# A change to a kernel

A Trainium2 kernel in Tile for eight cores. Each change is traced through the code before it is run; then its result is given, and at the end why.

## The reference

~~~python
import numpy as np
import jax
import jax.numpy as jnp
def _softmax(x, axis=-1):
    return jax.nn.softmax(x, axis=axis)
def _gelu(x):
    return jax.nn.gelu(x, approximate=True)
def _silu(x):
    return jax.nn.silu(x)
def _sigmoid(x):
    return jax.nn.sigmoid(x)
def _layernorm(x, axis=-1, eps=1e-05):
    m = jnp.mean(x, axis=axis, keepdims=True)
    v = jnp.var(x, axis=axis, keepdims=True)
    return (x - m) / jnp.sqrt(v + eps)
def _scatter_add(tgt, idx, src, axis=0):
    return tgt.at[idx].add(src)
def _segment_sum(src, seg, n):
    return jax.ops.segment_sum(src, seg, n)
kernel_name = 'mk_flamingo_gated_d1_seqx_r8_244991'
def setup_float32(seed: int=0):
    np.random.seed(seed)
    _w = jnp.asarray
    def _rec_inputs():
        import jax
        import jax.numpy as jnp
        _rk = jax.random.key(0)
        x = 7.22e-05 + 1 * jax.random.normal(jax.random.fold_in(_rk, 1), (2, 512, 128), jnp.float32)
        _lenS = 512 - jax.random.randint(jax.random.fold_in(_rk, 7), (2,), 0, max(1, 512 // 4) + 1, jnp.int32)
        _lenS2 = 154 - jax.random.randint(jax.random.fold_in(_rk, 8), (2,), 0, max(1, 154 // 4) + 1, jnp.int32)
        _ctx_768P = jax.random.normal(jax.random.fold_in(_rk, 11), (2, 16, 96), jnp.float32)
        _ctx_768c = jax.random.dirichlet(jax.random.fold_in(_rk, 511), 0.3 * jnp.ones((16,), jnp.float32), (2, 154))
        _ctx_768t = jnp.einsum('bsk,bkd->bsd', _ctx_768c, _ctx_768P)
        _ctx_768t = _ctx_768t * jax.lax.rsqrt(jnp.mean(jnp.square(_ctx_768t)) + 1e-12) * 0.953939
        ctx_768 = -0.000191848 + 0.999787 * (_ctx_768t + 0.3 * jax.random.normal(jax.random.fold_in(_rk, 611), (2, 154, 96), jnp.float32))
        _g = jax.random.normal(jax.random.fold_in(_rk, 9001), (2, 1), jnp.float32)
        _g = jnp.sign(_g) * jnp.maximum(jnp.abs(_g), 1.0) + (_g == 0) * 1.0
        g_xattn = _g[0]
        g_ffn = _g[1]
        return (x, ctx_768, g_xattn, g_ffn)
    x, ctx_768, g_xattn, g_ffn = _rec_inputs()
    def _L0_xattn_setup():
        import jax, jax.numpy as jnp
        import numpy as np
        NUM_HEADS = 16
        CLAMP = 10000.0
        key = jax.random.key(0)
        ks = jax.random.split(key, 8)
        B, Nq, Nkv, Cq, Ckv = (4, 256, 256, 128, 96)
        s_q = 1.0 / np.sqrt(Cq)
        s_kv = 1.0 / np.sqrt(Ckv)
        return {'query': jax.random.normal(ks[0], (B, Nq, Cq), jnp.float32), 'key_value': jax.random.normal(ks[1], (B, Nkv, Ckv), jnp.float32), 'Wq': jax.random.normal(ks[2], (Cq, Cq), jnp.float32) * s_q, 'bq': jnp.zeros((Cq,), jnp.float32), 'Wk': jax.random.normal(ks[3], (Ckv, Cq), jnp.float32) * s_kv, 'bk': jnp.zeros((Cq,), jnp.float32), 'Wv': jax.random.normal(ks[4], (Ckv, Cq), jnp.float32) * s_kv, 'bv': jnp.zeros((Cq,), jnp.float32), 'Wo': jax.random.normal(ks[5], (Cq, Cq), jnp.float32) * s_q, 'bo': jnp.zeros((Cq,), jnp.float32)}
    _L0_xattn_all = _L0_xattn_setup()
    _L0_xattn_in = {k: v for k, v in _L0_xattn_all.items() if k in ('Wq', 'bq', 'Wk', 'bk', 'Wv', 'bv', 'Wo', 'bo')}
    del _L0_xattn_all
    def _L0_ffn_setup():
        import jax, jax.numpy as jnp
        import numpy as np
        NUM_EXPERTS = 8
        N_EMBD = 128
        D_FF = 4 * N_EMBD
        B, S = (4, 256)
        key = jax.random.key(0)
        ks = jax.random.split(key, 6)
        x = jax.random.normal(ks[0], (B, S, N_EMBD), dtype=jnp.float32)
        gate_w = jax.random.normal(ks[1], (N_EMBD, NUM_EXPERTS), dtype=jnp.float32) * 0.02
        w1 = jax.random.normal(ks[2], (NUM_EXPERTS, N_EMBD, D_FF), dtype=jnp.float32) * 0.02
        b1 = jnp.zeros((NUM_EXPERTS, D_FF), dtype=jnp.float32)
        w2 = jax.random.normal(ks[3], (NUM_EXPERTS, D_FF, N_EMBD), dtype=jnp.float32) * 0.02
        b2 = jnp.zeros((NUM_EXPERTS, N_EMBD), dtype=jnp.float32)
        return {'x': x, 'gate_w': gate_w, 'w1': w1, 'b1': b1, 'w2': w2, 'b2': b2}
    _L0_ffn_all = _L0_ffn_setup()
    _L0_ffn_in = {k: v for k, v in _L0_ffn_all.items() if k in ('gate_w', 'w1', 'b1', 'w2', 'b2')}
    del _L0_ffn_all
    return {'x': x, 'ctx_768': ctx_768, 'g_xattn': g_xattn, 'g_ffn': g_ffn, 'L0_xattn_Wq': _L0_xattn_in['Wq'], 'L0_xattn_bq': _L0_xattn_in['bq'], 'L0_xattn_Wk': _L0_xattn_in['Wk'], 'L0_xattn_bk': _L0_xattn_in['bk'], 'L0_xattn_Wv': _L0_xattn_in['Wv'], 'L0_xattn_bv': _L0_xattn_in['bv'], 'L0_xattn_Wo': _L0_xattn_in['Wo'], 'L0_xattn_bo': _L0_xattn_in['bo'], 'L0_ffn_gate_w': _L0_ffn_in['gate_w'], 'L0_ffn_w1': _L0_ffn_in['w1'], 'L0_ffn_b1': _L0_ffn_in['b1'], 'L0_ffn_w2': _L0_ffn_in['w2'], 'L0_ffn_b2': _L0_ffn_in['b2']}
def reference_float32(x, ctx_768, g_xattn, g_ffn, L0_xattn_Wq, L0_xattn_bq, L0_xattn_Wk, L0_xattn_bk, L0_xattn_Wv, L0_xattn_bv, L0_xattn_Wo, L0_xattn_bo, L0_ffn_gate_w, L0_ffn_w1, L0_ffn_b1, L0_ffn_w2, L0_ffn_b2):
    import jax
    import jax.numpy as jnp
    def _L0_xattn_ref(query, key_value, Wq, bq, Wk, bk, Wv, bv, Wo, bo):
        import jax, jax.numpy as jnp
        import numpy as np
        NUM_HEADS = 16
        CLAMP = 10000.0
        B, Nq, Cq = query.shape
        Nkv = key_value.shape[1]
        H = NUM_HEADS
        D = Cq // H
        scale = D ** (-0.5)
        q = (query @ Wq + bq).reshape(B, Nq, H, D).transpose(0, 2, 1, 3)
        k = (key_value @ Wk + bk).reshape(B, Nkv, H, D).transpose(0, 2, 1, 3)
        v = (key_value @ Wv + bv).reshape(B, Nkv, H, D).transpose(0, 2, 1, 3)
        attn = jnp.einsum('bhqd,bhkd->bhqk', q, k) * scale
        attn = jnp.clip(attn, -CLAMP, CLAMP)
        attn = jax.nn.softmax(attn, axis=-1)
        attn = jnp.where(jnp.any(jnp.isnan(attn)), jnp.asarray(1.0 / Nkv, attn.dtype), attn)
        x = jnp.einsum('bhqk,bhkd->bqhd', attn, v).reshape(B, Nq, Cq)
        return x @ Wo + bo
    def _L0_ffn_ref(x, gate_w, w1, b1, w2, b2):
        import jax, jax.numpy as jnp
        import numpy as np
        NUM_EXPERTS = 8
        N_EMBD = 128
        D_FF = 4 * N_EMBD
        B, S = (4, 256)
        Bb, Ss, D = x.shape
        x_flat = x.reshape(-1, D)
        router_logits = x_flat @ gate_w
        router_probs = jax.nn.softmax(router_logits, axis=-1)
        expert_idx = jnp.argmax(router_probs, axis=-1)
        expert_w = jnp.take_along_axis(router_probs, expert_idx[:, None], axis=1)[:, 0]
        out = jnp.zeros_like(x_flat)
        for e in range(NUM_EXPERTS):
            h = jax.nn.gelu(x_flat @ w1[e] + b1[e], approximate=False)
            y = h @ w2[e] + b2[e]
            sel = expert_idx == e
            out = out + jnp.where(sel, expert_w, 0.0)[:, None] * y
        return out.reshape(Bb, Ss, D)
    x = x + jnp.tanh(g_xattn[0]) * _L0_xattn_ref(_layernorm(x, axis=-1), ctx_768, L0_xattn_Wq, L0_xattn_bq, L0_xattn_Wk, L0_xattn_bk, L0_xattn_Wv, L0_xattn_bv, L0_xattn_Wo, L0_xattn_bo)
    x = x + jnp.tanh(g_ffn[0]) * _L0_ffn_ref(_layernorm(x, axis=-1), L0_ffn_gate_w, L0_ffn_w1, L0_ffn_b1, L0_ffn_w2, L0_ffn_b2)
    return x
_drawn_inputs = setup_float32
def setup_float32(seed=0):
    import zlib
    import numpy as np
    out = dict(_drawn_inputs(seed))
    spreads = {'L0_xattn_bq': (0.0, 0.492),
     'L0_xattn_bk': (0.0, 0.8),
     'L0_xattn_bv': (0.0, 0.1),
     'L0_xattn_bo': (0.0, 0.1),
     'L0_ffn_b1': (0.0, 0.8),
     'L0_ffn_b2': (0.0, 0.52)}
    factors = {'L0_ffn_gate_w': 3.443, 'L0_ffn_w1': 6.788, 'L0_ffn_w2': 6.158}
    for name, (base, spread) in spreads.items():
        noise = np.random.default_rng([zlib.crc32(name.encode()), seed]).standard_normal(out[name].shape)
        drawn = base * np.exp(spread * noise) if base else spread * noise
        out[name] = jnp.asarray(drawn.astype(out[name].dtype))
    for name, factor in factors.items():
        out[name] = (out[name] * factor).astype(out[name].dtype)
    return out
def setup_inputs():
    return {k: jnp.asarray(v).astype(jnp.bfloat16) for k, v in setup_float32(0).items()}
def reference(**inputs):
    out = reference_float32(**{k: v.astype(jnp.float32) for k, v in inputs.items()})
    return jax.tree.map(lambda v: v.astype(jnp.bfloat16), out)
~~~

## The kernel

This version passes the check below.

~~~python
from concourse import mybir
BF = mybir.dt.bfloat16
F16 = mybir.dt.float16
F32 = mybir.dt.float32
AF = mybir.ActivationFunctionType
OP = mybir.AluOpType
AX = mybir.AxisListType
ET = mybir.EngineType
def input_shard_spec():
    return {
        "x": ("core_a", ("core_b", "hbm"), None),
        "ctx_768": ("core_a", None, None),
    }
def kernel(tc, ins, outs):
    nc = tc.nc
    out = outs[0]
    pe, dve, act, pool, sp = nc.tensor, nc.vector, nc.scalar, nc.gpsimd, nc.sync
    with tc.sbuf_pool(name="sb", bufs=1) as sb, tc.psum_pool(name="ps", bufs=1) as ps:
        def S(shape, dt, name):
            return sb.tile(shape, dt, name=name)
        def P(shape, dt, name, bank):
            return ps.tile(shape, dt, name=name, offset=bank * 2048)
        ident = S([128, 128], BF, "ident")
        onesb = S([128, 128], BF, "onesb")
        cmat = S([128, 128], BF, "cmat")
        x_s = S([128, 128], BF, "x_s")
        c_s = S([77, 192], BF, "c_s")
        wk = S([97, 128], BF, "wk")
        wv = S([97, 128], BF, "wv")
        wq = S([128, 128], BF, "wq")
        wo = S([128, 128], BF, "wo")
        bq = S([128, 1], BF, "bq")
        bqf = S([128, 1], F32, "bqf")
        bo = S([128, 1], BF, "bo")
        gw = S([128, 8], BF, "gw")
        g2 = S([128, 2], BF, "g2")
        w1 = S([128, 8, 512], BF, "w1")
        w2 = S([128, 8, 4, 128], BF, "w2")
        b1z = S([128, 512], BF, "b1z")
        b2z = S([128, 128], BF, "b2z")
        eps = S([128, 1], F32, "eps")
        cT = S([97, 256], BF, "cT")
        Vm = S([128, 4, 160], F16, "Vm")
        Vr = S([128, 544], F16, "Vr")
        OM = S([128, 160], F16, "OM")
        OR = S([128, 544], F16, "OR")
        ohP = S([128, 4, 32], F16, "ohP")
        mask = S([128, 4], F32, "mask")
        w1_d = ins["L0_ffn_w1"].rearrange("e d h -> d e h")
        w2_d = ins["L0_ffn_w2"].rearrange("e (p c) d -> p e (c d)", c=4)
        Km = [S([128, 128], F16, f"Km{j}") for j in range(4)]
        Pm = [S([128, 4, 128], BF, f"Pm{j}") for j in range(5)]
        sc = float(8 ** -0.5)
        M = S([128, 264], F16, "M")
        KmR = S([128, 4, 32], F16, "KmR")
        with tc.manual_schedule(engines={ET.PE, ET.Activation, ET.DVE, ET.Pool, ET.SP}):
            act.preload_act_table_set("natural_log_exp_and_others")
            dve.memset(onesb[:], 1.0)
            sp.dma_start(out=x_s[:], in_=ins["x"][0, :, :])
            sp.dma_start(out=wq[:], in_=ins["L0_xattn_Wq"][:, :])
            sp.dma_start(out=c_s[:], in_=ins["ctx_768"][0, :, :].rearrange("(p t) d -> p (t d)", t=2))
            sp.dma_start(out=wk[0:96, :], in_=ins["L0_xattn_Wk"][:, :])
            sp.dma_start(out=bq[:], in_=ins["L0_xattn_bq"][:].unsqueeze(1))
            sp.dma_start(out=wv[0:96, :], in_=ins["L0_xattn_Wv"][:, :])
            sp.dma_start(out=g2[:, 0:1], in_=ins["g_xattn"][:].unsqueeze(0).to_broadcast([128, 1]))
            sp.dma_start(out=g2[:, 1:2], in_=ins["g_ffn"][:].unsqueeze(0).to_broadcast([128, 1]))
            sp.dma_start(out=wo[:], in_=ins["L0_xattn_Wo"][:, :])
            pool.affine_select(ident[:], onesb[:], pattern=[[-1, 128]], compare_op=OP.is_equal, fill=0.0, base=0, channel_multiplier=1)
            pool.dma_start(out=wk[96:97, :], in_=ins["L0_xattn_bk"][:].unsqueeze(0))
            pool.dma_start(out=wv[96:97, :], in_=ins["L0_xattn_bv"][:].unsqueeze(0))
            pool.memset(b1z[:], -1e30)
            pool.dma_start(out=gw[:], in_=ins["L0_ffn_gate_w"][:, :])
            pool.dma_start(out=bo[:], in_=ins["L0_xattn_bo"][:].unsqueeze(1))
            for g in range(4):
                (sp, pool)[g % 2].dma_start(out=b1z[34 * g : 34 * g + 2, :], in_=ins["L0_ffn_b1"][2 * g : 2 * g + 2, :])
            pool.dma_start(out=b2z[0:8, :], in_=ins["L0_ffn_b2"][:, :])
            pool.memset(OR[:], 0.0)
            for g in range(4):
                pool.memset(OR[32 * g : 32 * g + 26, :].rearrange("p (c f) -> p c f", f=136)[:, :, 32 * g : 32 * g + 8], 1.0)
            pool.memset(ohP[:], 0.0)
            for i in range(4):
                e = slice(2 * i, 2 * i + 2)
                sp.dma_start(out=w1[:, e, :], in_=w1_d[:, e, :])
                sp.dma_start(out=w2[:, e, :, :].rearrange("p e c d -> p e (c d)"), in_=w2_d[:, e, :])
            dve.memset(eps[:], 1e-5)
            dve.memset(cT[:], 0.0)
            dve.memset(cT[96:97, 0:128], 1.0)
            dve.memset(cT[96:97, 128:256].rearrange("p (g k) -> p g k", g=4)[:, :, 0:26], 1.0)
            dve.memset(Vm[:], 0.0)
            dve.memset(OM[:], 0.0)
            dve.memset(OM[:].rearrange("p (j f) -> p j f", f=40)[:, :, 0:8], 1.0)
            dve.memset(Vr[:], 0.0)
            dve.tensor_reduce(mask[:], ident[:].rearrange("p (q j d) -> p j q d", q=4, j=4), AX.XY, OP.add)
            act.activation(cmat[:], ident[:], AF.Copy, bias=-1.0 / 128)
            act.activation(M[:, 0:128], ident[:], AF.Copy, bias=-1.0 / 128)
            act.activation(M[:, 136:264], ident[:], AF.Copy)
            def dummy(k, t):
                for _ in range(k):
                    pe.matmul(t, lhsT=onesb[:], rhs=onesb[:])
            p_R = P([128, 4, 128], F32, "p_R", 4)
            p_d = p_R[:, 0, :]
            dummy(14, p_d)
            p_xT = P([128, 128], BF, "p_xT", 0)
            pe.transpose(p_xT[:], x_s[:], ident[:])
            st1 = S([128, 6], F32, "st1")
            ag1 = S([128, 2], F32, "ag1")
            dve.bn_stats(st1[:], x_s[:])
            dve.bn_aggr(ag1[:], st1[:])
            xT = S([128, 128], BF, "xT")
            dummy(2, p_d)
            act.activation(xT[:], p_xT[:], AF.Copy)
            p_cs = P([128, 128], F32, "p_cs", 3)
            pe.matmul(p_cs[:], lhsT=onesb[:], rhs=wq[:])
            ln1 = S([128, 1], F32, "ln1")
            rs1 = S([128, 1], F32, "rs1")
            act.activation(ln1[:], ag1[:, 1:2], AF.Ln, bias=eps[:])
            ncs = S([128, 128], F32, "ncs")
            act.activation(ncs[:], p_cs[:], AF.Copy, scale=-1.0)
            act.activation(rs1[:], ln1[:], AF.Exp, scale=-0.5)
            p_XW = P([128, 128], F32, "p_XW", 2)
            dummy(1, p_d)
            pe.matmul(p_XW[:], lhsT=xT[:], rhs=wq[:])
            p_cT = P([96, 160], BF, "p_cT", 1)
            pe.transpose(p_cT[:, 0:77], c_s[:, 0:96], ident[0:77, 0:77])
            pe.transpose(p_cT[:, 80:157], c_s[:, 96:192], ident[0:77, 0:77])
            XW = S([128, 128], F16, "XW")
            dve.scalar_tensor_tensor(XW[:], ncs[:], ag1[:, 0:1], p_XW[:], OP.mult, OP.add)
            dg1 = S([128, 128], F16, "dg1")
            dve.tensor_scalar(dg1[:], ident[:], rs1[:], None, OP.mult)
            cTv = p_cT[:].rearrange("p (t k) -> p t k", t=2)
            act.activation(cT[0:96, 0:128].rearrange("p (t k) -> p t k", t=2), cTv[:, :, 0:64], AF.Copy)
            act.activation(
                cT[0:96, 128:256].rearrange("p (g k) -> p g k", g=4)[:, :, 0:26].rearrange("p g (t k) -> p g t k", t=2),
                cTv[:, :, 64:77].unsqueeze(1).to_broadcast([96, 4, 2, 13]),
                AF.Copy,
            )
            p_Q = P([128, 128], F32, "p_Q", 5)
            p_K = P([128, 160], F32, "p_K", 7)
            dummy(5, p_d)
            pe.matmul(p_K[:, 0:128], lhsT=wk[:], rhs=cT[:, 0:128], skip_group_check=True)
            pe.matmul(p_Q[:], lhsT=XW[:], rhs=dg1[:])
            pe.matmul(p_K[:, 128:160], lhsT=wk[:], rhs=cT[:, 128:160], skip_group_check=True)
            act.activation(bqf[:], bq[:], AF.Copy)
            QT = S([128, 128], F16, "QT")
            act.activation(QT[:], p_Q[:], AF.Identity, bias=bqf[:])
            for j in range(2):
                dve.tensor_scalar(Km[j][:], p_K[:, 0:128], mask[:, j : j + 1], None, OP.mult)
            p_V = P([128, 256], F32, "p_V", 6)
            dummy(2, p_d)
            pe.matmul(p_V[:, 0:128], lhsT=cT[:, 0:128], rhs=wv[:])
            pe.matmul(p_V[:, 128:256], lhsT=cT[:, 128:256], rhs=wv[:])
            p_S = P([128, 4, 512], F32, "p_S", 0)
            def scores(j0):
                for j in (j0, j0 + 1):
                    for q in range(4):
                        s = slice(32 * q, 32 * q + 32)
                        pe.matmul(p_S[:, q, 128 * j : 128 * j + 128], lhsT=Km[j][s, 0:128], rhs=QT[s, :])
            p_O = P([128, 128], F32, "p_O", 5)
            p_Z = P([128, 128], F32, "p_Z", 6)
            def exp(j):
                if j < 4:
                    act.activation(Pm[j][:], p_S[:, :, 128 * j : 128 * j + 128], AF.Exp, scale=sc)
                else:
                    act.activation(Pm[4][:], p_R[:], AF.Exp, scale=sc)
            def values(j):
                if j < 4:
                    kw = dict(start=j == 0, stop=j == 3, skip_group_check=True)
                    for q in range(4):
                        s = slice(32 * q, 32 * q + 32)
                        pe.matmul(p_Z[s, :], lhsT=OM[:, 32 * j : 32 * j + 32], rhs=Pm[j][:, q, :], **kw)
                    for q in range(4):
                        s = slice(32 * q, 32 * q + 32)
                        pe.matmul(p_O[s, :], lhsT=Vm[:, q, 32 * j : 32 * j + 32], rhs=Pm[j][:, q, :], **kw)
                else:
                    kw = dict(start=False, stop=False, skip_group_check=True)
                    for c in range(4):
                        pe.matmul(p_Z[:], lhsT=OR[:, 128 * c : 128 * c + 128], rhs=Pm[4][:, c, :], **kw)
                        pe.matmul(p_O[:], lhsT=Vr[:, 128 * c : 128 * c + 128], rhs=Pm[4][:, c, :], **kw)
            ga = S([128, 2], F32, "ga")
            gsn = S([128, 2], F32, "gsn")
            gt = S([128, 2], F32, "gt")
            ge = S([128, 2], F32, "ge")
            gd = S([128, 2], F32, "gd")
            gr = S([128, 2], F32, "gr")
            gn = S([128, 2], F32, "gn")
            woT = S([128, 128], BF, "woT")
            WoM = S([128, 264], F16, "WoM")
            boM = S([1, 264], F16, "boM")
            dummy(2, p_d)
            scores(0)
            exp(0)
            dve.tensor_copy(
                Vm[:].rearrange("p q (j f) -> p q j f", f=40)[:, :, :, 0:8],
                p_V[:, 0:128].rearrange("p (q j d) -> p q j d", q=4, j=4),
            )
            dve.scalar_tensor_tensor(
                KmR[:],
                p_K[:, 128:160].unsqueeze(1).to_broadcast([128, 4, 32]),
                1.0,
                mask[:].unsqueeze(2).to_broadcast([128, 4, 32]),
                OP.mult,
                OP.mult,
            )
            for j in range(2, 4):
                dve.tensor_scalar(Km[j][:], p_K[:, 0:128], mask[:, j : j + 1], None, OP.mult)
            for c in range(4):
                for g in range(4):
                    s = slice(32 * g, 32 * g + 32)
                    pe.matmul(p_R[s, c, :], lhsT=KmR[s, c, :], rhs=QT[s, :], tile_position=(32 * g, 32 * g))
            exp(1)
            for g in range(4):
                s = slice(32 * g, 32 * g + 32)
                o = Vr[s, :].rearrange("p (c f) -> p c f", f=136)[:, :, 32 * g : 32 * g + 8]
                i = p_V[s, 128 + 32 * g : 160 + 32 * g].rearrange("p (c d) -> p c d", c=4)
                dve.tensor_copy(o, i)
            p_oT = P([128, 128], BF, "p_oT", 7)
            pe.transpose(p_oT[:], wo[:], ident[:])
            dve.tensor_copy(woT[:], p_oT[:])
            dve.scalar_tensor_tensor(ga[:], g2[:], -1.0, g2[:], OP.mult, OP.max)
            dve.tensor_scalar(gsn[:], g2[:], 0.0, 2.0, OP.is_ge, OP.mult)
            values(0)
            p_g = P([128, 8], F32, "p_g", 7)
            pe.matmul(p_g[:], lhsT=cmat[:], rhs=gw[:])
            dve.tensor_scalar(M[:, 128:136], p_g[:], 0.5, None, OP.mult)
            exp(4)
            act.activation(ge[:], ga[:], AF.Exp, scale=-2.0)
            scores(2)
            values(1)
            exp(2)
            dve.tensor_scalar(gd[:], ge[:], 1.0, None, OP.add)
            dve.tensor_scalar(gn[:], ge[:], -1.0, 1.0, OP.mult, OP.add)
            dve.reciprocal(gr[:], gd[:])
            dve.scalar_tensor_tensor(gn[:], gsn[:], -1.0, gn[:], OP.add, OP.mult)
            dve.tensor_tensor(gt[:], gn[:], gr[:], OP.mult)
            p_wm = P([128, 264], F32, "p_wm", 7)
            pe.matmul(p_wm[:], lhsT=woT[:], rhs=M[:])
            dve.tensor_scalar(WoM[:], p_wm[:], gt[:, 0:1], None, OP.mult)
            p_bo = P([1, 264], F32, "p_bo", 4)
            pe.matmul(p_bo[:], lhsT=bo[:], rhs=M[:])
            dve.tensor_scalar(boM[:], p_bo[:], gt[0:1, 0:1], None, OP.mult)
            values(4)
            exp(3)
            values(2)
            p_h = [P([128, 4, 128], F32, f"p_h{i}", i) for i in range(4)]
            p_d = p_h[3][:, 0, :]
            values(3)
            lnZ = S([128, 128], F32, "lnZ")
            rZ = S([128, 128], F32, "rZ")
            oT = S([128, 128], F16, "oT")
            act.activation(lnZ[:], p_Z[:], AF.Ln)
            act.activation(rZ[:], lnZ[:], AF.Exp, scale=-1.0)
            dve.tensor_tensor(oT[:], p_O[:], rZ[:], OP.mult)
            p_C = P([128, 128], F32, "p_C", 7)
            p_X = P([128, 136], F32, "p_X", 4)
            for t, c in ((p_C, slice(0, 128)), (p_X, slice(128, 264))):
                pe.matmul(t[:], lhsT=xT[:], rhs=M[:, c], start=True, stop=False)
                pe.matmul(t[:], lhsT=onesb[0:1, :], rhs=boM[:, c], start=False, stop=False)
            dummy(6, p_d)
            for t, c in ((p_C, slice(0, 128)), (p_X, slice(128, 264))):
                pe.matmul(t[:], lhsT=oT[:], rhs=WoM[:, c], start=False, stop=True)
            dummy(16, p_d)
            sq = S([128, 128], F32, "sq")
            ssq = S([128, 1], F32, "ssq")
            ln2 = S([128, 1], F32, "ln2")
            rs2 = S([128, 1], F32, "rs2")
            act.activation(sq[:], p_C[:], AF.Square, accum_out=ssq[:])
            act.activation(ln2[:], ssq[:], AF.Ln, scale=1.0 / 128, bias=eps[:])
            x1 = S([128, 128], F16, "x1")
            act.activation(x1[:], p_C[:], AF.Copy)
            act.activation(rs2[:], ln2[:], AF.Exp, scale=-0.5)
            act.preload_act_table_set("gelu_and_others")
            mx = S([128, 1], F32, "mx")
            oh = S([128, 8], F32, "oh")
            mA = S([128, 2], F32, "mA")
            dve.tensor_reduce(mx[:], p_X[:, 0:8], AX.X, OP.max)
            dve.tensor_scalar(oh[:], p_X[:, 0:8], mx[:], None, OP.is_equal)
            dve.tensor_reduce(mA[:], oh[:].rearrange("p (i t) -> p t i", t=2), AX.X, OP.max)
            dve.tensor_copy(ohP[:, :, 0:8], oh[:].unsqueeze(1).to_broadcast([128, 4, 8]))
            p_oh = P([128, 128], F32, "p_oh", 7)
            pe.matmul(p_oh[:], lhsT=ohP[:].rearrange("p g e -> p (g e)"), rhs=ident[:])
            dg2 = [S([128, 128], F16, f"dg2{t}") for t in range(2)]
            xnT = [S([128, 128], F16, f"xnT{t}") for t in range(2)]
            for t in range(2):
                dve.tensor_scalar(dg2[t][:], ident[:], rs2[:], mA[:, t : t + 1], OP.mult, OP.mult)
            p_n = [P([128, 128], F32, f"p_n{t}", (5, 6)[t]) for t in range(2)]
            for t in range(2):
                pe.matmul(p_n[t][:], lhsT=x1[:], rhs=dg2[t][:])
            ohT = S([128, 128], F16, "ohT")
            dve.tensor_copy(ohT[:], p_oh[:])
            for t in range(2):
                dve.tensor_copy(xnT[t][:], p_n[t][:])
            b1v = b1z[:].rearrange("p (m c) -> p m c", c=4)
            for c in range(4):
                for i in range(4):
                    s = slice(32 * i, 32 * i + 8)
                    pe.matmul(p_h[i][:, c, :], lhsT=b1v[s, :, c], rhs=ohT[s, :], start=c == 0, stop=False, skip_group_check=True)
            hx = S([128, 1], F32, "hx")
            dve.scalar_tensor_tensor(hx[:], mx[:], -1.0, rs2[:], OP.mult, OP.mult)
            th = S([128, 8], F32, "th")
            act.activation(th[:], p_X[:, 0:8], AF.Tanh, scale=rs2[:], bias=hx[:])
            td = S([128, 8], F32, "td")
            tr = S([128, 8], F32, "tr")
            te = S([128, 8], F32, "te")
            ts = S([128, 1], F32, "ts")
            tw = S([128, 1], F32, "tw")
            sg = S([128, 1], F32, "sg")
            gAB = S([128, 2], F32, "gAB")
            x1r = S([128, 128], F32, "x1r")
            dve.tensor_copy(x1r[:], p_X[:, 8:136])
            dve.tensor_scalar(td[:], th[:], -1.0, 1.0, OP.mult, OP.add)
            dve.reciprocal(tr[:], td[:])
            dve.scalar_tensor_tensor(te[:], th[:], 1.0, tr[:], OP.add, OP.mult)
            dve.tensor_reduce(ts[:], te[:], AX.X, OP.add)
            dve.reciprocal(tw[:], ts[:])
            dve.tensor_tensor(sg[:], tw[:], gt[:, 1:2], OP.mult)
            dve.tensor_scalar(gAB[:], mA[:], sg[:], None, OP.mult)
            p_B = P([128, 128], F32, "p_B", 7)
            base = S([128, 128], F32, "base")
            h = []
            for i in range(4):
                for t in range(2):
                    w1v = w1[:, 2 * i + t, :].rearrange("p (m c) -> p m c", c=4)
                    for c in range(4):
                        pe.matmul(p_h[i][:, c, :], lhsT=w1v[:, :, c], rhs=xnT[t][:], start=False, stop=t == 1 and c == 3, skip_group_check=True)
                hi = S([128, 4, 128], BF, f"h{i}")
                act.activation(hi[:], p_h[i][:], AF.Gelu)
                h.append(hi)
            pe.matmul(p_B[:], lhsT=ohT[0:8, :], rhs=b2z[0:8, :])
            dve.scalar_tensor_tensor(base[:], p_B[:], sg[:], x1r[:], OP.mult, OP.add)
            p_Y = [P([128, 128], F32, f"p_Y{t}", (5, 6)[t]) for t in range(2)]
            for i, t in ((0, 0), (0, 1), (1, 0), (1, 1), (2, 0), (3, 0), (2, 1), (3, 1)):
                for c in range(4):
                    pe.matmul(p_Y[t][:], lhsT=h[i][:, c, :], rhs=w2[:, 2 * i + t, c, :], start=i == 0 and c == 0, stop=i == 3 and c == 3)
            accA = S([128, 128], F32, "accA")
            acc = S([128, 128], BF, "mine")
            dve.scalar_tensor_tensor(accA[:], p_Y[0][:], gAB[:, 0:1], base[:], OP.mult, OP.add)
            dve.scalar_tensor_tensor(acc[:], p_Y[1][:], gAB[:, 1:2], accA[:], OP.mult, OP.add)
        every = S([128, 1024], BF, "every")
        with tc.collective(replica_groups=[list(range(8))], shared_outs=[every[:]], sems=1) as cc:
            (recv,) = cc.sems
            cc.remote_dma_broadcast_einops(every[:], acc[:], remote_sem=recv, repeat="R (p f) d -> S (R p) (f d)", sizes={"f": 8})
            cc.wait_inc(recv, 16, acquire=[every[:]])
        nc.sync.dma_start(out=out[:, :, :].flatten().rearrange("(p f) -> p f", p=128), in_=every[:])
~~~

## The check

Each version is built for the chip and then run in the instruction-level simulator with its race detector on. The run must end, and the outputs must be finite and agree with the reference within bounds. A version can fail by a data race, a semaphore race, a deadlock, NaN or inf, wrong values, a read of memory that it has not written, or a refusal by the build. The simulator fills memory that was never written with NaN and refuses most reads of bytes that still belong to an earlier tile. Tile gives a tile its slot at its first write; tiles of one tag take their slots in the order in which the code first writes them, while other ready work may be reordered; a deadlock over slots is found when the kernel is built.

## Change 1, to the kernel above

~~~diff
--- before.py
+++ after.py
@@ -49,7 +49,7 @@
         w1_d = ins["L0_ffn_w1"].rearrange("e d h -> d e h")
         w2_d = ins["L0_ffn_w2"].rearrange("e (p c) d -> p e (c d)", c=4)
         Km = [S([128, 128], F16, f"Km{j}") for j in range(4)]
-        Pm = [S([128, 4, 128], BF, f"Pm{j}") for j in range(5)]
+        Pm = [S([128, 4, 128], F16, f"Pm{j}") for j in range(5)]
         sc = float(8 ** -0.5)
         M = S([128, 264], F16, "M")
         KmR = S([128, 4, 32], F16, "KmR")
~~~

### Trace

1. The diff has one hunk. `Pm = [S([128, 4, 128], BF, f"Pm{j}") for j in range(5)]` becomes `F16`. It touches five SBUF tiles, Pm0 to Pm4. No shape, PSUM bank, semaphore, index or name changes.

2. Space: a tile holds 4*128 elements of 2 bytes, 1024 bytes per partition, in both dtypes. The five tiles keep 5120 bytes, so nothing moves and no growth arises.

3. Writers. `act.activation(Pm[j][:], p_S[:, :, 128 * j : 128 * j + 128], AF.Exp, scale=sc)` runs for j = 0, 1, 2, 3. `act.activation(Pm[4][:], p_R[:], AF.Exp, scale=sc)` runs for the remainder. The destination is SBUF, so the 4-byte rule on PSUM writes does not apply. The Trainium skill says ScalarE computes in FP32 internally, so the only new step is rounding to fp16 at the output. QT and M are already fp16 outputs of the same engine.

4. Readers. For j = 0 `values(0)` multiplies `OM[:, 0:32]` and `Vm[:, q, 0:32]` by `Pm[0][:, q, :]`; j = 2 uses columns 64:96, and j = 3 columns 96:128. `values(4)` uses `OR` and `Vr` at c = 0 to 3. All four stationary tiles are F16, so these products were fp16 by bf16 and become fp16 by fp16. That pair already occurs in `lhsT=Km[j][s, 0:128], rhs=QT[s, :]`. The matmul accumulates in fp32 as before, and since that pair already occurs in the passing kernel, operand legality is settled.

5. Order: the sequence exp(0), values(0), exp(4), values(1), exp(2), values(4), exp(3), values(2), values(3) is unchanged. Each Pm tile is written once, whole, before its reader, and no bank or tile is shared differently. Does the dtype open a race? No access range differs, so none opens.

6. Range: does exp fit in fp16? The largest fp16 value is 65504, whose logarithm is 11.09, and no maximum is subtracted before `AF.Exp`. A scaled score above 11.09 would leave the finite range. Then `p_Z` would be inf, `lnZ` inf, `rZ` 0, and inf times 0 in `oT` would give NaN. This must be estimated from the inputs.

7. Query side: a normalised row through Wq with variance 1/128 has channel variance near 1. bq adds 0.492 squared, 0.24, giving about 1.24. Key side: context mean square is near 0.91 + 0.09 = 1.0, Wk keeps it, and bk adds 0.64, giving about 1.64. Over 8 channels with scale 8 ** -0.5 the score variance is about 1.24 * 1.64 = 2.0, a deviation of 1.43. The limit therefore stands at about 7.7 deviations.

8. The tail is heavier than Gaussian, because it is a sum of eight products. There are 2*16*512*154, about 2.5 million, scores. Treating the sum as a difference of two gamma variables gives roughly 5e-8 per score at 11.09, or 0.1 expected exceedances at uniform variance.

9. Step 8 needs a correction: Dirichlet weights at 0.3 are uneven, so a context row dominated by one prototype has key variance of 2.4 to 3.4. About 4 % of rows reach 2.4 and 1 % reach 2.8. Including them raises the expected count to about 0.3 to 0.5, and exceedances cluster, so the probability of any is lower. The likely maximum is near 10, where exp gives 22026 and fits. The risk remains open but is less likely than not.

10. Low end: a score of -10 gives 4.5e-5, which fp16 holds as a subnormal with a spacing of 6e-8. Very small weights lose digits, yet they are negligible beside the row sum. Zero-padded key columns give exp(0) = 1, and their rows in OR and Vr decide their weight as before. For ordinary weights fp16 has three more mantissa bits than bf16, so agreement should improve.

11. Sums: `p_Z` and `p_O` are fp32, and `lnZ` and `rZ` are F32. A large finite row sum causes no overflow there, and oT is a weighted average of values of order one.

12. Weighing: layout, legality and order hold. The one real danger is overflow in the exp write into `Pm`, which would appear as inf or NaN. The estimate places the maximum slightly under the limit. The riskiest access is the `AF.Exp` write, supported by `scale=sc` and the input sizes rather than by any clamp. The forecast is a pass, with NaN or inf as the main alternative.

Verdict before the run: it passes the check (chance of passing: 73 in 100).

### Result

The version produced NaN or inf.

~~~text
concourse.bass_interp.WorkerFailure: Worker process crashed during simulation: 1 (exit code 1)
Worker 1 raised bass_rust.NonfiniteError: Pm4_134 has 1 nonfinite elements, 0.006103515625%
~~~

## Trying a fix

Step 6 named this overflow. Worker 1 reports one nonfinite element in `Pm4`; 0.006103515625% is 1 in 16384, likely one `Pm[4][:, c, :]` slice read by `values(4)`. A common negative bias on every `AF.Exp` that writes `Pm` keeps fp16 and cancels between `p_O` and `p_Z`.

~~~diff
--- before.py
+++ after.py
@@ -40,4 +40,5 @@
         b2z = S([128, 128], BF, "b2z")
         eps = S([128, 1], F32, "eps")
+        shift = S([128, 1], F32, "shift")
         cT = S([97, 256], BF, "cT")
         Vm = S([128, 4, 160], F16, "Vm")
@@ -84,4 +85,5 @@
                 sp.dma_start(out=w2[:, e, :, :].rearrange("p e c d -> p e (c d)"), in_=w2_d[:, e, :])
             dve.memset(eps[:], 1e-5)
+            dve.memset(shift[:], -4.0)
             dve.memset(cT[:], 0.0)
             dve.memset(cT[96:97, 0:128], 1.0)
@@ -160,7 +162,7 @@
             def exp(j):
                 if j < 4:
-                    act.activation(Pm[j][:], p_S[:, :, 128 * j : 128 * j + 128], AF.Exp, scale=sc)
+                    act.activation(Pm[j][:], p_S[:, :, 128 * j : 128 * j + 128], AF.Exp, scale=sc, bias=shift[:])
                 else:
-                    act.activation(Pm[4][:], p_R[:], AF.Exp, scale=sc)
+                    act.activation(Pm[4][:], p_R[:], AF.Exp, scale=sc, bias=shift[:])
             def values(j):
                 if j < 4:
~~~

A bias of -4 raises the largest allowed scaled score from 11.09 to 15.09, far into the estimated tail. Numerator and denominator both shrink by exp(-4), so `oT` is unchanged. fp16 becomes subnormal below a score of about -5.7, where weights are negligible. `shift` adds 4 bytes of data per partition and follows the pattern of `eps`. The remaining risk is an even larger score. Chance of passing: 93 in 100.

The patched version passed the check.

The pass confirms that a common bias of -4 keeps all five `Pm` tiles in fp16 and finite on these inputs; the patched version was not run on a chip. The patch cures the fault and keeps the whole change, at the price of fp16 precision for the smallest weights. The pass does not give the largest score, so how much margin remains below 15.09 is unknown, and other inputs could exceed it.

## Why change 1 failed

An unshifted exponential is safe only in a dtype whose range holds it. `AF.Exp` subtracts no row maximum here, and before the change bf16, with the exponent range of fp32, kept a score just above the fp16 limit finite. A constant subtracted from all scores cancels in the quotient of `p_O` and `p_Z`. The fault lies in the values and not in a rule of the checker: fp16 has no finite value for such an exp on a chip either, though no run on a chip is shown.

The trace in hindsight. Step 9 went wrong: "The likely maximum is near 10, where exp gives 22026 and fits." Step 6 had already found the right write and the right limit of 11.09, but a rough tail estimate was allowed to outweigh them, although an expected count of 0.3 to 0.5 already means, for independent scores, a chance of about 26 to 39 % of at least one overflow.

Step 7 averaged one variance, about 2.0, over all heads. `bq`, `bk` and the weights are fixed draws shared by every query and key, with only 8 channels in a head, so the score variance can differ from head to head; no step treated that spread. The inputs are deterministic (`jax.random.key(0)`, seeded noise), so the largest `attn` before the softmax in the printed reference could be computed rather than estimated.

Step 6 also placed the NaN too late: it would arise already in `values(4)`, from inf times the zeros of `OR`, before `oT`. Step 12 called the range unclamped and still forecast a pass. Step 5's list leaves out `exp(1)`, which the code issues between `exp(0)` and `values(0)`; the slip does not bear on the failure.

To carry over. When an unshifted exp output moves from bf16 to fp16, compare the largest scaled score for the actual inputs, per head with its biases, against 11.09; a mean-variance estimate that lands just below the limit does not close the question.
